# A change to a kernel

A Trainium2 kernel in Tile. Each change is traced through the code before it is run; then its result is given, and at the end why.

## The kernel

This version passes the check below. Parts that the changes do not touch are left out, as marked.

~~~python
from contextlib import ExitStack
import concourse.bass as bass
import concourse.tile as tile
from concourse import mybir
from concourse.masks import make_identity
from concourse._compat import with_exitstack
F32 = mybir.dt.float32
F32R = mybir.dt.float32r
I32 = mybir.dt.int32
U8 = mybir.dt.uint8
AF = mybir.ActivationFunctionType
ALU = mybir.AluOpType
AX = mybir.AxisListType
PSUM = bass.MemoryType.PSUM
P = 128
S = 128
DIM = 512
H = 16
DH = 64
NC = DIM // P
NP = H // 2
NQ = H * DH
WC = 18 * DH
BANKS = (
# ... lines 25 to 27 left out
KEYC = (16 * DH, 0)
VALC = (17 * DH, DH)
QHEADS = (((14, 16),), ((0, 4), (4, 8), (8, 12), (12, 16)))
QCOLS = (((0, 16, 0),), ((0, 16, 2 * DH),))
HQ = S // 2
KC = 3 * HQ
KN = KC + 2
NT = 4
SQ = 32
NS = S // SQ
SCALED = (1, 3)
MB = 2
EPS = 1e-5
NEG = -1e38
BIG = 3e38
NORM2_MIN = 1e-24
ENGINES = {
    mybir.EngineType.PE,
    mybir.EngineType.DVE,
    mybir.EngineType.Activation,
    mybir.EngineType.Pool,
}
@with_exitstack
def tile_two_attention_layers(ctx: ExitStack, tc: tile.TileContext, a, out: bass.AP):
    nc = tc.nc
    x = a["x"]
    B = x.shape[0]
    def pool(name, bufs, **kw):
        return ctx.enter_context(tc.tile_pool(name=name, bufs=bufs, **kw))
    const = pool("const", 1)
    def cons(shape, name, dt=F32):
        return const.tile(shape, dt, tag=name, name=name)
    wts = pool("wts", 1)
    stg = pool("stg", 1)
    p1 = pool("p1", 1)
    p2 = pool("p2", 2)
    p4 = pool("p4", 4)
    ps = pool("s", 5)
# ... lines 66 to 70 left out
    mid = pdr.tile([B, S, DIM], F32, tag="mid", name="mid")
    bias1 = pdr.tile([P, 4, 2, KN], F32, tag="bias1", name="bias1")
    ident = cons([P, P], "ident")
    neghalf = cons([P, 7], "neghalf")
    NB = 2
# ... lines 76 to 90 left out
    masks = (a["mask_BxS_bk0"], a["mask_BxS_bf1"])
    def pow_neghalf(t, n):
        nc.gpsimd.tensor_tensor(t, t, neghalf[:, 0:n], ALU.pow)
    def ln_stats(src, root=True):
        st = p4.tile([P, 6], F32, tag="st", name="st")
        nc.vector.bn_stats(st, src)
        mv = p4.tile([P, 2], F32, tag="mv", name="mv")
        nc.vector.bn_aggr(mv, st)
        rs = p4.tile([P, 1], F32, tag="rs", name="rs")
        if root:
            ln_root((mv, rs))
        return mv, rs
    def ln_root(stats):
        mv, rs = stats[0:2]
        nc.gpsimd.tensor_scalar_add(rs, mv[:, 1:2], EPS)
        pow_neghalf(rs, 1)
    def split_lo(lo, src, hi):
        nc.vector.tensor_tensor(lo, src, hi.bitcast(F32), ALU.subtract)
    def in_both(t, row):
        for m in range(2):
            nc.sync.dma_start(out=t[m * DH : (m + 1) * DH, :], in_=row[:, None])
    def null_bias(L):
        t = p1.tile([P, 4, 2], F32, tag=f"nbias{L}", name="nbias")
        rows = a[names[L][5]].rearrange("(g m t) -> m g t", m=2, t=2)
        for m in range(2):
            with nc.allow_non_contiguous_dma(reason="8 biases, once"):
                nc.sync.dma_start(
                    out=t[m * HQ : (m + 1) * HQ], in_=rows[m].partition_broadcast(HQ)
                )
        return t
    def null_halves(L, col):
        hi, lo = nulls[L]
        nc.vector.tensor_copy(hi, col)
        split_lo(lo, col, hi)
    def prep_layer(L, w, raws):
        g_in, Wq, Wkv = (a[n] for n in names[L][0:3])
        def first():
            w["gin"] = p1.tile([P, NC], F32, tag=f"gin{L}", name="gin")
            with nc.allow_non_contiguous_dma(reason="512 gains, once"):
                nc.sync.dma_start(out=w["gin"], in_=g_in.rearrange("(c p) -> p c", p=P))
            w["wh"] = wts.tile([P, NC, WC], F32R, tag=f"wh{L}", name="wh")
            w["wl"] = wts.tile([P, NC, WC], F32R, tag=f"wl{L}", name="wl")
        def load(c):
            cs = slice(c * P, (c + 1) * P)
            raw = w["raw", c] = raws(c)
            for h0, nh, n0 in QCOLS[L]:
                nc.sync.dma_start(
                    out=raw[:, n0 : n0 + nh * DH], in_=Wq[cs, h0 * DH : (h0 + nh) * DH]
                )
            nk_ = 1 if VALC[L] == KEYC[L] + DH else 2
            for n0, k0 in ((KEYC[L], 0), (VALC[L], DH))[0:nk_]:
                width = 2 * DH // nk_
                nc.sync.dma_start(out=raw[:, n0 : n0 + width], in_=Wkv[cs, k0 : k0 + width])
        def high(c, n0=0, n1=WC):
            nc.scalar.activation(
                w["wh"][:, c, n0:n1], w["raw", c][:, n0:n1], AF.Copy,
                scale=w["gin"][:, c : c + 1],
            )
        def low(c, n0=0, n1=WC):
            nc.vector.scalar_tensor_tensor(
                w["wl"][:, c, n0:n1], w["raw", c][:, n0:n1], w["gin"][:, c : c + 1],
                w["wh"][:, c, n0:n1].bitcast(F32), ALU.mult, ALU.subtract,
            )
        return first, load, high, low
    def prep_out(L, w, raws, held):
        Wo = a[names[L][3]].rearrange("(c p) m -> p c m", p=P)
        tags = ("woh", "wol") if L == 0 else ("wh0", "wl0")
        def first():
            for k, part in enumerate(("woh", "wol")):
                w[part] = wts.tile([P, NP, DIM], F32R, tag=tags[k], name=part)
        def load(m):
            w["rawo", m] = raws(m)
            nc.sync.dma_start(out=w["rawo", m], in_=Wo[:, held * m : held * m + held, :])
        def part(hp):
            return w["rawo", hp // held][:, hp % held, :]
        def high(hp):
            if "woh" not in w:
                first()
            nc.scalar.copy(w["woh"][:, hp, :], part(hp))
        def low(hp):
            split_lo(w["wol"][:, hp, :], part(hp), w["woh"][:, hp, :])
        def gain():
            w["gout"] = p1.tile([P, DIM], F32, tag="gout", name="gout")
            nc.sync.dma_start(out=w["gout"], in_=a[names[L][4]].partition_broadcast(P))
# ... lines 175 to 177 left out
    def by_column(t):
        return t.rearrange("p (c k b) -> p c b k", b=2, k=SQ)
    def columns(t):
        return t.rearrange("p (c b k) -> p c b k", b=2, k=SQ)
    def causal():
        both = p1.tile([P, KC + S], F32, tag="yn", name="causal")
        rows = both[:, KC:]
# ... lines 185 to 194 left out
    def load_bias0(g):
        raw = p1.tile([P, 2, KC], F32, tag=f"o{'hl'[g % 2]}{g // 2}", name="rawb")
        for m in range(2):
            heads = a["fside_16xSxS_0"][4 * g + 2 * m : 4 * g + 2 * m + 2]
            half = slice(m * HQ, (m + 1) * HQ)
            for q, c0, c1 in ((0, 0, HQ), (HQ, HQ, KC)):
                nc.sync.dma_start(
                    out=raw[half, :, c0:c1],
                    in_=heads[:, q : q + HQ, 0 : c1 - c0].rearrange("t q k -> q t k"),
                )
        return raw
    def place_null(out, nb):
        nc.scalar.copy(out[:, :, 0 :: KN - 1], nb[:, :, None].to_broadcast([P, 2, 2]))
    def bias0(raw, hidden, nb, out):
        nc.gpsimd.tensor_tensor(
            raw, raw, hidden[:, None, :].to_broadcast([P, 2, KC]), ALU.add
        )
        for t in range(2):
            nc.scalar.copy(columns(out[:, t, 1 : KC + 1]), by_column(raw[:, t, :]))
        place_null(out, nb)
    def prep_bias1():
        d = {}
        def rows():
            big = wts.tile([P, 7, DIM], F32, tag="wh1", name="rows")
# ... lines 219 to 224 left out
            d["w1"] = wts.tile([P, NC, DIM], F32, tag="wl1", name="w1")
# ... lines 226 to 244 left out
        def null_norm():
            nn = d["nn"] = cons([P, 1], "nn")
            nc.vector.scalar_tensor_tensor(ks2, ks2, 8.0, d["ksc"], ALU.mult, ALU.mult)
            sq = p2.tile([P, DH], F32, tag="sq", name="sq")
            nc.vector.tensor_tensor(sq, nk, nk, ALU.mult)
            nc.vector.tensor_reduce(nn, sq, AX.X, ALU.add)
        def null_root():
            nc.gpsimd.tensor_scalar_max(d["nn"], d["nn"], NORM2_MIN)
            pow_neghalf(d["nn"], 1)
        def null_key():
            col = d["nn"]
            nc.vector.scalar_tensor_tensor(
                col, col, d["q_scale"], d["k_scale"], ALU.mult, ALU.mult
            )
            nc.vector.scalar_tensor_tensor(col, col, 8.0, nkcol, ALU.mult, ALU.mult)
            null_halves(1, col)
        def position():
            posi = d["posi"] = p4.tile([P, 1], I32, tag="posi", name="posi")
            nc.gpsimd.iota(posi, [[0, 1]], base=0, channel_multiplier=1)
        def first():
            d["h"] = p1.tile([P, 2, DIM], F32, tag="work", name="h0")
            h = d["h"][:, 0, :]
            pos = p4.tile([P, 1], F32, tag="pos", name="pos")
            nc.vector.tensor_copy(pos, d["posi"])
            nc.vector.scalar_tensor_tensor(h, d["w0"], pos, d["b0"], ALU.mult, ALU.add)
            d["stats"] = ln_stats(h, root=False)
        def second():
            ps = d["ps"] = ps_tr.tile([P, DIM], F32, tag="tr", name="ps_h1")
            for c in range(NC):
                nc.tensor.matmul(
                    ps, d["hT", 0][:, c, :], d["w1"][:, c, :],
                    start=(c == 0), stop=(c == NC - 1),
                )
        def third():
            d["h"] = p1.tile([P, 2, DIM], F32, tag="work", name="h1")
            h = d["h"][:, 0, :]
            nc.vector.tensor_tensor(h, d["ps"], d["b1"], ALU.add)
            d["stats"] = ln_stats(h, root=False)
        def root():
            ln_root(d["stats"])
        def half(n):
            mv, rs = d["stats"]
            h = d["h"][:, 0, :]
            nc.vector.scalar_tensor_tensor(
                h, h, mv[:, 0:1], d[f"g{n}"], ALU.subtract, ALU.mult
            )
            nc.vector.tensor_scalar(h, h, rs, 0.5, ALU.mult, ALU.mult)
        def tanh():
            nc.scalar.activation(d["h"][:, 1, :], d["h"][:, 0, :], AF.Tanh)
        def silu():
            h, th = (d["h"][:, k, :] for k in range(2))
            nc.vector.scalar_tensor_tensor(h, th, 1.0, h, ALU.add, ALU.mult)
        def turn():
            ps = d["ps"] = ps_tr.tile([P, NC, P], F32, tag="tr", name="ps_hT")
            for c in range(NC):
                nc.tensor.transpose(ps[:, c, :], d["h"][:, 0, c * P : (c + 1) * P], ident)
        def turned(n):
            nc.vector.tensor_copy(d["hT", n], d["ps"])
        def table():
            pst = d["ps"] = ps_tr.tile([H, P], F32, tag="tr", name="ps_table")
            for c in range(NC):
                nc.tensor.matmul(
                    pst, d["w2"][:, c, :], d["hT", 1][:, c, :],
                    start=(c == 0), stop=(c == NC - 1),
                )
        def rows_of_table():
            work = p1.tile([P, 2, DIM], F32, tag="work", name="table")
# ... lines 312 to 314 left out
            scratch = pdr.tile([2, 8, 2 * P], F32, tag="scratch", name="scratch")
# ... lines 316 to 318 left out
            d["raw"] = wts.tile([P, 4, 2, KC], F32, tag="wh1", name="raw_bias")
# ... lines 320 to 329 left out
            d["bias"] = wts.tile([P, 4, 2, KN], F32, tag="wl1", name="bias1")
        def in_order(g):
            for t in range(2):
                nc.scalar.copy(
                    columns(d["bias"][:, g, t, 1 : KC + 1]), by_column(d["raw"][:, g, t, ::-1])
                )
            place_null(d["bias"][:, g], d["nb"][:, g])
            nc.sync.dma_start(out=bias1[:, g], in_=d["bias"][:, g])
        steps = [("", rows), ("", null_norm), ("", null_root), ("", null_key)]
        for n in range(2):
            steps += (
                [("", position), ("DVE", first)] if n == 0
                else [("products", second), ("sums", third)]
            )
            steps += [
                ("", root), ("DVE", half, n), ("ACT", tanh), ("DVE", silu), ("turn", turn),
                ("turned", turned, n),
            ]
        steps += [("products", table), ("sums", rows_of_table)]
        return steps + [("ACT", in_order, m) for m in range(4)]
    mu8s, masked = {}, set()
    def mask_rows(L, b):
        g = b // MB
        if (L, g) not in mu8s:
            mu8 = mu8s[L, g] = p2.tile([P, MB, KC], U8, tag="mu8", name="mu8")
            rows = masks[L][g * MB : (g + 1) * MB]
            nc.sync.dma_start(out=mu8[:, :, HQ:KC], in_=rows.partition_broadcast(P))
            nc.sync.dma_start(out=mu8[:, :, 0:HQ], in_=rows[:, 0:HQ].partition_broadcast(P))
    def mask_row(L, b):
        g = b // MB
        madd = madds[g % 2]
        if (L, g) not in masked:
            masked.add((L, g))
            for k in range(MB):
                nc.gpsimd.tensor_scalar(
                    columns(madd[:, k, 1 : KC + 1]), by_column(mu8s[L, g][:, k]), -NEG, NEG,
                    ALU.mult, ALU.add,
                )
        return madd[:, b % MB, :]
    class Duo:
        def __init__(self, d):
            self.d = d
            self.done = set()
            self.x, self.ps, self.q = {}, {}, {}
        def input(self, part, i):
            if part not in self.x:
                self.x[part] = p1.tile([P, NC, 2, P], F32R, tag=part, name=part)
            return self.x[part][:, :, i, :]
        def direct(self, n, k, chunks=None):
            w = ws[0]
            xh, xl = (self.x[part] for part in ("xh", "xl"))
            passes = ((w["wh"], xh), (w["wl"], xh), (w["wh"], xl))
            steps = chunks or [(4 * k + i) for i in range(4)]
            for i in steps:
                hp, i = divmod(i, 3 * NC)
                c, m = divmod(i, 3)
                if hp == 0 and i == 0:
# ... lines 387 to 389 left out
                    self.ps[n] = pool_.tile([P, 2 - n // 3, 2, P], F32, tag=tag, name="pqT")
# ... lines 391 to 397 left out
        def queries(self, n):
            if n not in self.q:
                self.q[n] = [
                    p1.tile([P, 2, 2, 2, HQ], F32R, tag=f"qT{part}{n}", name="qT")
                    for part in "hl"
                ]
            return self.q[n]
        def parts(self, n):
            for t in self.queries(n):
                yield t.rearrange("p b f m r -> p m (b f) r")[:, 0 : 2 - n // 3]
            yield self.ps[n].rearrange("p m b (f r) -> p m (b f) r", r=HQ)
        def direct_high(self, n):
            hi, _, src = self.parts(n)
            nc.scalar.copy(hi, src)
        def direct_low(self, n):
            hi, lo, src = self.parts(n)
            split_lo(lo, src, hi)
    class Batch:
        def __init__(self, L, b, t):
            self.L, self.b, self.t = L, b, t
            self.w = ws[L]
            self.src = (x if L == 0 else mid)[b]
            self.done = set()
            self.duo = duos[b // 2] if L == 0 else None
            self.ps, self.rn = {}, {}
            self.q, self.pt_q, self.rows = {}, {}, {}
            self.sim, self.s, self.tt, self.turned = {}, {}, {}, {}
            self.oh, self.ol = {}, {}
        def load(self, tag=None):
            self.x = p2.tile([P, DIM], F32, tag=tag or "x", name="x")
            nc.sync.dma_start(out=self.x, in_=self.src)
            if not tag:
                self.load_mask()
        def load_mask(self):
            mask_rows(self.L, self.b)
        def reload(self):
            self.xr = p2.tile([P, DIM], F32, tag="xr", name="xr")
            nc.sync.dma_start(out=self.xr, in_=self.src)
        def stats(self):
            self.st_x = ln_stats(self.x, root=False)
        def root(self):
            ln_root(self.st_x)
            mv, rs = self.st_x
            self.shift = p4.tile([P, 1], F32, tag="shift", name="shift")
            nc.gpsimd.tensor_scalar(self.shift, mv[:, 0:1], rs, -1.0, ALU.mult, ALU.mult)
        def norm(self):
            xn = p2.tile([P, DIM], F32, tag="xn", name="xn")
            o, i = xn, self.x
            if self.t > 3:
                o = o.rearrange("p (c b k) -> p c b k", c=NC, b=NS)
                i = i.rearrange("p (c k b) -> p c b k", c=NC, b=NS)
            nc.scalar.activation(o, i, AF.Identity, bias=self.shift, scale=self.st_x[1])
            self.x = xn
        def turn_x(self):
            if self.t < 4:
                pt = ps_tr.tile([P, NC, P], F32, tag="tr", name="pt_x")
                for c in range(NC):
                    nc.tensor.transpose(pt[:, c, :], self.x[:, c * P : (c + 1) * P], ident)
                self.xT = pt.rearrange("p c (i q) -> p i c q", q=SQ)
                return
            tt = self.tt["x"] = p2.tile([P, NS, NC, SQ], F32, tag="tt", name="tt")
            nc.vector.transpose(
                tt.rearrange("p b c i -> p c b i"),
                self.x.rearrange("p (c b k) -> p c b k", c=NC, b=NS),
            )
        def send_x(self):
            if self.t > 3:
                self.turned["x"] = pdr.tile(
                    [NS, P, NC * SQ], F32, tag=f"turnedx{self.t % 2}", name="turned"
                )
                nc.sync.dma_start(
                    out=self.turned["x"].rearrange("i (k b) n -> (i k) b n", b=NS),
                    in_=self.tt["x"].rearrange("p b c i -> p b (c i)"),
                )
        def fetch_x(self):
            if self.t > 3:
                self.xT = p1.tile([P, NS, NC, SQ], F32, tag="xT", name="xT")
                nc.sync.dma_start(
                    out=self.xT.rearrange("p i c q -> p i (c q)"),
                    in_=self.turned["x"].rearrange("i p n -> p i n"),
                )
        def input(self, part):
            if self.duo:
                return self.duo.input(part, self.b % 2)
            return p1.tile([P, NC, P], F32R, tag=part, name=part)
        def norm_high(self):
            self.xh = self.input("xh")
            nc.scalar.copy(self.by_square(self.xh), self.xT)
        def norm_low(self):
            self.xl = self.input("xl")
            engine = nc.vector if self.t < 4 else nc.gpsimd
            engine.tensor_tensor(
                self.by_square(self.xl), self.xT, self.by_square(self.xh).bitcast(F32),
                ALU.subtract,
            )
        def project(self, n, k, steps=None, columns=None):
# ... lines 494 to 498 left out
            for i in steps or range(e * k, e * k + e):
                if n not in self.ps:
                    self.ps[n] = ps_q.tile([P, nn], F32, tag="q", name="pq")
# ... lines 502 to 507 left out
        def first_query(self, n):
            h0, h1 = QHEADS[self.L][n]
            return BANKS[self.L][n][1] - (h1 - h0) * DH if self.L else 0
        def take(self, n):
            ps = self.ps[n]
            h0, h1 = QHEADS[self.L][n]
            e = self.first_query(n)
            if self.L == 0:
                self.rows[n] = p1.tile([P, (h1 - h0) * DH], F32, tag="q0", name="q")
                nc.scalar.copy(self.rows[n], ps[:, e : e + 2 * DH])
                return
            cols = [e + k * DH for k in range(h1 - h0)]
            if n == 0:
                cols = [KEYC[1]] + cols
                self.rn = p4.tile([P, H + 1], F32, tag="rn", name="rn")
            rn = self.norms(n)
            for k, c in enumerate(cols):
                sq = p2.tile([P, DH], F32, tag="sq", name="sq")
                nc.scalar.activation(
                    sq, ps[:, c : c + DH], AF.Square, accum_out=rn[:, k : k + 1],
                )
        def norms(self, n):
            h0, h1 = QHEADS[1][n]
            return self.rn[:, h0 + (n > 0) : h1 + 1]
        def power(self, n):
            rn = self.norms(n)
            nc.gpsimd.tensor_scalar_max(rn, rn, NORM2_MIN)
            pow_neghalf(rn, rn.shape[1])
        def part(self, columns, n, width):
            e = columns[self.L] - BANKS[self.L][n][0]
            return self.ps[n][:, e : e + width]
        def value(self):
            self.v = p4.tile([P, DH], F32, tag="v", name="v")
            nc.vector.tensor_tensor(self.v, self.part(VALC, 0, DH), nvrow, ALU.subtract)
        def other_value(self):
            self.vx = p4.tile([P, DH], F32, tag="vx", name="vx")
            nc.sync.dma_start(out=self.vx[0:HQ], in_=self.v[HQ:S])
            nc.sync.dma_start(out=self.vx[HQ:S], in_=self.v[0:HQ])
        def key(self):
            self.mx, self.den = (
                p4.tile([P, 4, 2, 2], F32, tag=name, name=name) for name in ("mx", "den")
            )
            self.rd = p4.tile([P, 4, 2, 3], F32, tag="rd", name="rd")
            self.kd = p1.tile([P, 2, DH], F32, tag="kd", name="kd")
            k2 = self.part(KEYC, 0, DH)[:, None, :].to_broadcast([P, 2, DH])
            if self.L == 0:
                nc.vector.tensor_scalar_mul(self.kd, k2, DH**-0.5)
            else:
                nc.vector.scalar_tensor_tensor(
                    self.kd, k2, self.rn[:, 0:1],
                    ks2[:, None, :].to_broadcast([P, 2, DH]), ALU.mult, ALU.mult,
                )
        def scale(self, n):
            h0, h1 = QHEADS[1][n]
            nh = h1 - h0
            e = self.first_query(n)
            rn = self.rn[:, 1 + h0 : 1 + h1]
            self.rows[n] = p1.tile([P, nh * DH], F32, tag=("q0", "q1")[n % 2], name="q")
            nc.vector.tensor_tensor(
                self.rows[n].rearrange("p (h d) -> p h d", d=DH),
                self.ps[n][:, e:].rearrange("p (h d) -> p h d", d=DH),
                rn[:, :, None].to_broadcast([P, nh, DH]),
                ALU.mult,
            )
        def key_T(self):
            self.pk = ps_tr.tile([P, P], F32, tag="tr", name="pt_k")
            nc.tensor.transpose(self.pk, self.kd.rearrange("p t d -> p (t d)"), ident)
        def key_parts(self, t):
            half = slice(t * DH, (t + 1) * DH)
            for k in (self.kh, self.kl):
                yield columns(k[half, t, 1 : S + 1])
            yield by_column(self.pk[half, :])
        def null_part(self, t, k):
            if self.b < NB:
                half = slice(t * DH, (t + 1) * DH)
                to = (self.kh, self.kl)[k][half, t, 0 :: S + 1]
                (nc.vector.tensor_copy if k else nc.scalar.copy)(
                    to, nulls[self.L][k][half].to_broadcast([DH, 2])
                )
        def key_high(self):
            self.kh, self.kl = kbh[self.t % NB], kbl[self.t % NB]
            for t in range(2):
                hi, _, src = self.key_parts(t)
                nc.scalar.copy(hi, src)
                self.null_part(t, 0)
        def key_low(self):
            for t in range(2):
                hi, lo, src = self.key_parts(t)
                split_lo(lo, src, hi)
                self.null_part(t, 1)
        def query_T(self, n):
            m = (QHEADS[self.L][n][1] - QHEADS[self.L][n][0]) // 2
            pt = self.pt_q[n] = ps_tr.tile([P, m, P], F32, tag="tr", name="pt_q")
            for k in range(m):
                nc.tensor.transpose(pt[:, k, :], self.rows[n][:, k * P : (k + 1) * P], ident)
        def query_parts(self, n):
            if self.L == 0:
                for t in self.duo.queries(3):
                    yield t[:, self.b % 2, :, 1, :]
                yield self.pt_q[n].rearrange("p m (f r) -> p (m f) r", r=HQ)
                return
            if n not in self.q:
                part = "hl"[self.t % 2]
                self.q[n] = p1.tile([P, 2, 2, 2, HQ], F32R, tag=f"qT{part}{n}", name="qT")
            for k in range(2):
                yield self.q[n][:, k].rearrange("p f m r -> p m f r")
            yield self.pt_q[n].rearrange("p m (f r) -> p m f r", r=HQ)
        def query_high(self, n):
            hi, _, src = self.query_parts(n)
            nc.scalar.copy(hi, src)
        def query_low(self, n):
            hi, lo, src = self.query_parts(n)
            split_lo(lo, src, hi)
        def mask(self):
            self.mrow = mask_row(self.L, self.b)
        def bias_mask(self, g):
            s = self.s[g] = ps.tile([P, 2, KN], F32, tag="s", name="s")
            nc.gpsimd.tensor_tensor(
                s, self.w["bias", g], self.mrow[:, None, :].to_broadcast([P, 2, KN]), ALU.add,
            )
        def query(self, g, f):
            for k in range(2):
                t = self.duo.q[g][k][:, self.b % 2, f] if self.L == 0 else self.q[g][:, k, f]
                yield t.rearrange("p m r -> p (m r)")
        def logits(self, g):
            sim = self.sim[g] = ps_sim.tile([P, 2 * (KN + 2)], F32, tag="sim", name="sim")
            for f in range(2):
                qh, ql = self.query(g, f)
                kh, kl = (k[:, :, 0 : HQ * (f + 1) + 2] for k in (self.kh, self.kl))
                o = self.of_half(sim, f)
                nc.tensor.matmul(o, qh, kh, start=True, stop=False)
                nc.tensor.matmul(o, qh, kl, start=False, stop=False)
                nc.tensor.matmul(o, ql, kh, start=False, stop=True)
        def of_half(self, sim, f):
            o = sim[:, 0 : 2 * (HQ + 2)] if f == 0 else sim[:, 2 * (HQ + 2) :]
            return o.rearrange("p (t k) -> p t k", t=2)
        def keys(self, f):
            return slice((HQ + 1) * f, HQ + 1 + f * (S + 1))
        def peak(self, g):
            for f in range(2):
                for t in range(2):
                    s = self.s[g][:, t, self.keys(f)]
                    nc.vector.tensor_tensor_reduce(
                        s, self.of_half(self.sim[g], f)[:, t, f : (HQ + 1) * (f + 1)], s, -1.0,
                        BIG, ALU.add, ALU.min, self.mx[:, g, t, f : f + 1],
                    )
        def exps(self, g):
            for f in range(2):
                for t in range(2):
                    s = self.s[g][:, t, self.keys(f)]
                    nc.scalar.activation(
                        s, s, AF.Exp, bias=self.mx[:, g, t, f : f + 1], scale=-1.0,
                        accum_out=self.den[:, g, t, f : f + 1],
                    )
        def recip(self, g):
            den, rd = self.den[:, g], self.rd[:, g]
            nc.vector.reciprocal(rd[:, :, 0:1], den[:, :, 0:1])
            nc.vector.reciprocal(rd[:, :, 1:3], den[:, :, 1:2].to_broadcast([P, 2, 2]))
        def by_scale(self, g):
            return self.L == 1 and g in SCALED
        def weigh_scaled(self, g):
            if self.by_scale(g):
                for f in range(2):
                    for t in range(2):
                        s = self.s[g][:, t, 1 + f * HQ : 1 + HQ + f * S]
                        nc.scalar.activation(s, s, AF.Copy, scale=self.rd[:, g, t, f : f + 1])
        def weigh(self, g):
            if not self.by_scale(g):
                s = self.s[g][:, :, 1 : KC + 1].rearrange("p t (c k) -> p t c k", k=HQ)
                nc.gpsimd.tensor_tensor(
                    s, s, self.rd[:, g, :, :, None].to_broadcast([P, 2, 3, HQ]), ALU.mult
                )
        def turn(self, g):
            h, e = divmod(g, 2)
            if h not in self.tt:
                self.tt[h] = p2.tile([P, 6, 2, 2, SQ], F32, tag="tt", name="tt")
            nc.vector.transpose(
                self.tt[h][:, :, e].rearrange("p b t i -> p t b i"),
                self.s[g][:, :, 1 : KC + 1].rearrange("p t (b k) -> p t b k", k=SQ),
            )
        def send(self, h):
            self.turned[h] = pdr.tile(
                [3, P, 2, 4 * SQ], F32, tag=f"turned{h}{self.t % 2}", name="turned"
            )
            nc.sync.dma_start(
                out=self.turned[h].rearrange("c p b n -> p c (b n)"),
                in_=self.tt[h].rearrange("p (c b) g t i -> p c (b g t i)", b=2),
            )
        def fetch(self, h):
            if h == 0:
                self.pT = p1.tile([P, 3, 4, 4 * SQ], F32, tag="pT", name="pT")
            nc.sync.dma_start(
                out=self.pT[h * HQ : (h + 1) * HQ].rearrange("p c i n -> p (c i) n"),
                in_=self.turned[h].rearrange("c (i k) b n -> (k b) (c i) n", i=NS),
            )
        def values(self):
            self.av = [ps_tr.tile([P, 4, 2, HQ], F32, tag="tr", name="av") for h in range(2)]
            for c in (1, 2, 0):
                for h in range(2):
                    half = slice(h * HQ, (h + 1) * HQ)
                    v = self.v if (c > 1) == (h > 0) else self.vx
                    w = self.pT[half, c].rearrange("p (m i) (g t q) -> p t g m i q", m=2, t=2, q=SQ)
                    for t in range(2):
                        nc.tensor.matmul(
# ... lines 712 to 715 left out
        def by_square(self, o):
            return o.rearrange("p c (i q) -> p i c q", q=SQ)
        def values_high(self, h):
            self.oh[h] = p1.tile([P, 4, 2, HQ], F32R, tag=f"oh{h}", name="oh")
            nc.scalar.activation(self.oh[h], self.av[h], AF.Identity, bias=nvcol)
        def values_low(self, h):
            self.ol[h] = p1.tile([P, 4, 2, HQ], F32R, tag=f"ol{h}", name="ol")
            nc.vector.scalar_tensor_tensor(
                self.ol[h], self.av[h], nvcol, self.oh[h].bitcast(F32), ALU.add, ALU.subtract
            )
        def output(self, c):
            w = self.w
            if c == 0:
                self.y = ps_y.tile([P, DIM], F32, tag="y", name="y")
            oh, ol = (
                o[c // 4][:, c % 4].rearrange("p f r -> p (f r)") for o in (self.oh, self.ol)
            )
            for k, (lhs, rhs) in enumerate(((oh, w["woh"]), (oh, w["wol"]), (ol, w["woh"]))):
                nc.tensor.matmul(
                    self.y, lhs, rhs[:, c, :],
                    start=(c == 0 and k == 0), stop=(c == NP - 1 and k == 2),
                )
        def out_stats(self):
            self.st = ln_stats(self.y, root=False)
        def out_root(self):
            ln_root(self.st)
        def out_norm(self):
            self.yn = p1.tile([P, DIM], F32, tag="yn", name="yn")
            nc.vector.scalar_tensor_tensor(
                self.yn, self.y, self.st[0][:, 0:1], self.w["gout"], ALU.subtract, ALU.mult
            )
        def residual(self):
            nc.vector.scalar_tensor_tensor(
                self.xr, self.yn, self.st[1], self.xr, ALU.mult, ALU.add
            )
        def store(self):
            nc.sync.dma_start(out=(mid if self.L == 0 else out)[self.b], in_=self.xr)
    ws = ({}, {})
    duos = [Duo(d) for d in range(B // 2)]
    items = [[Batch(L, b, L * B + b) for b in range(B)] for L in range(2)]
    def do(item, step):
        if step not in item.done:
            item.done.add(step)
            name, *args = step
            getattr(item, name)(*args)
    def begin():
        w = ws[0]
        raw = wts.tile([P, NC, WC], F32, tag="wh1", name="raw")
        rawo = wts.tile([P, NP, DIM], F32, tag="wl1", name="rawo")
        first, load, high, low = prep_layer(0, w, lambda c: raw[:, c, :])
        outs = prep_out(0, w, lambda m: rawo[:, 4 * m : 4 * m + 4, :], 4)
        duo, pair, more = duos[0], items[0][0:2], items[0][2:4]
        def do_all(which, *steps):
            for step in steps:
                for b in which:
                    do(b, (step,))
        def load_x(which, tag):
            for b in which:
                b.load(tag)
                b.done.add(("load",))
# ... lines 776 to 795 left out
        sq = p2.tile([P, DH], F32, tag="sq", name="sq")
# ... lines 797 to 805 left out
        for c in range(NC):
            if c:
                high(c)
            low(c)
        def direct(n, *steps):
            duo.direct(n, None, [
                3 * NC * hp + 3 * c + m for hp in range(2 - n // 3) for c, m in steps
            ])
# ... lines 814 to 842 left out
        for g in range(4):
            w["bias", g] = wts.tile([P, 2, KN], F32, tag=f"bias{g}", name="bias0")
            bias0(rawb[g], hidden, nb[:, g], w["bias", g])
        return outs
    STEPS = (
        (
# ... lines 849 to 894 left out
            (4.04199, 0, ("out_stats",)), (4.04696, 0, ("out_norm",)),
            (4.05193, 0, ("out_root",)), (4.05691, 0, ("reload",)), (4.06188, 0, ("residual",)),
            (4.06685, 0, ("store",)), (4.07182, 1, ("project", 0, 0)),
            (4.07680, 1, ("project", 0, 1)), (4.08177, 1, ("project", 0, 2)),
            (4.08674, 1, ("take", 0)), (4.09171, 1, ("key",)), (4.10166, 1, ("value",)),
            (4.10663, 1, ("key_T",)), (4.11160, 1, ("key_high",)),
            (4.11166, 1, ("other_value",)), (4.11657, 1, ("key_low",)),
            (4.12155, 1, ("query_T", 0)), (4.12652, 1, ("query_high", 0)),
            (4.13149, 1, ("query_low", 0)), (4.13646, 1, ("bias_mask", 0)),
            (4.14144, 1, ("logits", 0)), (4.14641, 1, ("peak", 0)), (4.15138, 1, ("exps", 0)),
            (4.15635, 1, ("recip", 0)), (4.16133, 1, ("weigh", 0)), (4.16630, 1, ("turn", 0)),
            (4.17127, 1, ("bias_mask", 1)), (4.17624, 1, ("logits", 1)),
            (4.18122, 1, ("peak", 1)), (4.18619, 1, ("exps", 1)), (4.19116, 1, ("recip", 1)),
            (4.19613, 1, ("weigh", 1)), (4.20110, 1, ("turn", 1)), (4.20608, 1, ("send", 0)),
            (4.21105, 1, ("fetch", 0)), (4.21602, 1, ("bias_mask", 2)),
            (4.22099, 1, ("logits", 2)), (4.22597, 1, ("peak", 2)), (4.23094, 1, ("exps", 2)),
            (4.23591, 1, ("recip", 2)), (4.24088, 1, ("weigh", 2)), (4.24586, 1, ("turn", 2)),
            (4.25083, 1, ("bias_mask", 3)), (4.25580, 1, ("logits", 3)),
            (4.26077, 1, ("peak", 3)), (4.26575, 1, ("exps", 3)), (4.27072, 1, ("recip", 3)),
            (4.27569, 1, ("weigh", 3)), (4.28066, 1, ("turn", 3)), (4.28564, 1, ("send", 1)),
            (4.29061, 1, ("fetch", 1)), (4.30055, 1, ("values",)),
            (4.31050, 1, ("values_high", 0)), (4.31547, 1, ("values_low", 0)),
            (4.32044, 1, ("values_high", 1)), (4.32541, 1, ("values_low", 1)),
            (4.33039, 1, ("output", 0)), (4.33536, 1, ("output", 1)),
            (4.34033, 1, ("output", 2)), (4.34530, 1, ("output", 3)),
            (4.35028, 1, ("output", 4)), (4.35525, 1, ("output", 5)),
            (4.36022, 1, ("output", 6)), (4.36519, 1, ("output", 7)),
            (4.37017, 1, ("out_stats",)), (4.37514, 1, ("out_norm",)),
            (4.38011, 1, ("out_root",)), (4.38508, 1, ("reload",)), (4.39006, 1, ("residual",)),
            (4.39503, 1, ("store",)),
        ),
        (
            (7.20000, ("load",)), (7.20818, ("stats",)), (7.21636, ("root",)),
            (7.22455, ("norm",)), (7.23273, ("turn_x",)), (7.24091, ("send_x",)),
            (7.24909, ("fetch_x",)), (7.25727, ("mask",)), (7.26545, ("norm_high",)),
            (7.27364, ("norm_low",)), (7.28182, ("project", 0, 0)),
            (7.29000, ("project", 0, 1)), (7.29818, ("project", 0, 2)), (7.30636, ("take", 0)),
            (7.32273, ("power", 0)), (7.33091, ("key",)), (7.33909, ("value",)),
            (7.34727, ("key_T",)), (7.34909, ("other_value",)), (7.35545, ("key_high",)),
            (7.36364, ("key_low",)), (7.37182, ("scale", 0)), (7.38000, ("query_T", 0)),
            (7.38818, ("query_high", 0)), (7.39636, ("query_low", 0)),
            (7.40455, ("project", 1, 0)), (7.41273, ("project", 1, 1)),
            (7.42091, ("project", 1, 2)), (7.42909, ("take", 1)), (7.43727, ("power", 1)),
            (7.44545, ("scale", 1)), (7.45364, ("query_T", 1)), (7.46182, ("query_high", 1)),
            (7.47000, ("query_low", 1)), (7.47818, ("project", 2, 0)),
            (7.48636, ("project", 2, 1)), (7.49455, ("project", 2, 2)), (7.50273, ("take", 2)),
            (7.51091, ("power", 2)), (7.51909, ("scale", 2)), (7.52727, ("query_T", 2)),
            (7.53545, ("query_high", 2)), (7.54364, ("query_low", 2)),
            (7.55182, ("project", 3, 0)), (7.56000, ("project", 3, 1)),
            (7.56818, ("project", 3, 2)), (7.57636, ("take", 3)), (7.58455, ("power", 3)),
            (7.59273, ("scale", 3)), (7.60091, ("query_T", 3)), (7.60909, ("query_high", 3)),
            (7.61727, ("query_low", 3)), (7.63364, ("bias_mask", 0)), (7.64182, ("logits", 0)),
            (7.65000, ("peak", 0)), (7.65818, ("exps", 0)), (7.66636, ("recip", 0)),
            (7.67455, ("weigh_scaled", 0)), (7.68273, ("weigh", 0)), (7.69091, ("turn", 0)),
            (7.69909, ("bias_mask", 1)), (7.70727, ("logits", 1)), (7.71545, ("peak", 1)),
            (7.72364, ("exps", 1)), (7.73182, ("recip", 1)), (7.74000, ("weigh_scaled", 1)),
            (7.74818, ("weigh", 1)), (7.75636, ("turn", 1)), (7.76455, ("send", 0)),
            (7.77273, ("fetch", 0)), (7.78091, ("bias_mask", 2)), (7.78909, ("logits", 2)),
            (7.79727, ("peak", 2)), (7.80545, ("exps", 2)), (7.81364, ("recip", 2)),
            (7.82182, ("weigh_scaled", 2)), (7.83000, ("weigh", 2)), (7.83818, ("turn", 2)),
            (7.84636, ("bias_mask", 3)), (7.85455, ("logits", 3)), (7.86273, ("peak", 3)),
            (7.87091, ("exps", 3)), (7.87909, ("recip", 3)), (7.88727, ("weigh_scaled", 3)),
            (7.89545, ("weigh", 3)), (7.90364, ("turn", 3)), (7.91182, ("send", 1)),
            (7.92000, ("fetch", 1)), (7.93636, ("values",)), (7.95273, ("values_high", 0)),
            (7.96091, ("values_low", 0)), (7.96909, ("values_high", 1)),
            (7.97727, ("values_low", 1)), (7.98545, ("output", 0)), (7.99364, ("output", 1)),
            (8.00182, ("output", 2)), (8.01000, ("output", 3)), (8.01818, ("output", 4)),
            (8.02636, ("output", 5)), (8.03455, ("output", 6)), (8.04273, ("output", 7)),
            (8.05091, ("out_stats",)), (8.05909, ("out_norm",)), (8.06727, ("out_root",)),
            (8.07545, ("reload",)), (8.08364, ("residual",)), (8.09182, ("store",)),
        ),
    )
    OUT_STEPS = (
        (
            (-1114.32, "high", 7), (-980.40, "high", 2), (-683.58, "high", 0), (-617.27, "high", 1), (-469.49, "low", 7), (-450.74, "low", 2), (-310.34, "high", 6),
            (-265.85, "high", 3), (-240.91, "high", 4),
            (-114.51, "low", 0),
            (-38.67, "low", 1), (-32.66, "high", 5), (68.37, "gain"), (78.53, "low", 3), (109.89, "low", 4),
            (110.17, "low", 5), (114.05, "low", 6),
        ),
        (
            (34.21, "high", 1), (45.26, "high", 2), (48.75, "bias", 0), (52.17, "bias", 2),
            (65.73, "bias", 1), (69.21, "high", 0), (69.96, "low", 2), (70.10, "high", 3),
            (71.27, "low", 3), (71.88, "load", 3), (76.22, "low", 0), (76.64, "low", 1),
            (77.60, "high", 7), (77.98, "low", 7), (80.87, "bias", 3), (82.63, "load", 2),
            (84.80, "high", 4), (86.63, "high", 5), (87.50, "low", 4), (95.09, "high", 6), (97.41, "low", 5), (98.96, "low", 6), (104.32, "gain"), ),
    )
    SPAN = (32.5, 17.0)
    START = (0, B // 2 * SPAN[0] + 106.105)
    ROOM = 0.0
    plan = []
    def at(L, time, f, *args):
        plan.append((START[L] + time, f, *args))
    for d, duo in enumerate(duos):
        for time, i, step in STEPS[0]:
            at(0, (d + time) * SPAN[0], do, duo if i < 0 else items[0][2 * d + i], step)
    for b, item in enumerate(items[1]):
        for time, step in STEPS[1]:
            at(1, (b + time) * SPAN[1], do, item, step)
    with tc.manual_schedule(engines=ENGINES):
        outs = begin()
        for time, name, *args in OUT_STEPS[0]:
            at(0, time, outs[name], *args)
        def with_room(time, steps):
            for kind, f, *args in steps:
                if kind in ("turn", "products"):
                    time += (ROOM - time) % SPAN[0]
                else:
                    time += 0.01 if kind in ("turned", "sums") else 5
                at(0, time, f, *args)
            return time
        time = with_room(5 * SPAN[0], prep_bias1())
        first, load, high, low = prep_layer(
            1, ws[1], lambda c: stg.tile([P, WC], F32, tag="stage", name="raw")
        )
        steps = [("", first)]
        for c in range(NC):
            steps += [
                ("", load, c), ("ACT", high, c), ("DVE", low, c),
            ]
        time = with_room(time, steps)
        assert time < (B // 2 - 1) * SPAN[0]
        def rawo(m):
            held, tag = (p1, "work") if m % 2 else (stg, "stage")
            return held.tile([P, 2, DIM], F32, tag=tag, name="rawo")
        outs1 = prep_out(1, ws[1], rawo, 2)
        for m in range(2):
            at(0, time, outs1["load"], m)
        def bias(g):
            ws[1]["bias", g] = wts.tile([P, 2, KN], F32, tag=f"bias{g}", name="bias")
            nc.sync.dma_start(out=ws[1]["bias", g], in_=bias1[:, g])
        outs1["bias"] = bias
        for time, name, *args in OUT_STEPS[1]:
            at(1, time, outs1[name], *args)
        for _, f, *args in sorted(plan, key=lambda step: step[0]):
            f(*args)
_INS = [
    "x", "fside_16xSxS_0", "cond_64", "mask_BxS_bk0", "mask_BxS_bf1",
# ... lines 1033 to 1038 left out
def kernel(**inputs):
# ... lines 1040 to 1044 left out
    nc = _bacc.Bacc("TRN2", target_bir_lowering=False, num_devices=1)
    arrays, args = {}, {}
    for name in _INS:
        arr = _np.ascontiguousarray(inputs[name])
        arrays[f"in_{name}_dram"] = arr
        args[name] = nc.dram_tensor(
            f"in_{name}_dram", arr.shape, _mybir.dt.from_np(arr.dtype), kind="ExternalInput"
        ).ap()
    out = nc.dram_tensor(
# ... lines 1054 to 1060 left out
~~~

## The check

Each version is built for the chip and then run in the instruction-level simulator with its race detector on. The run must end, and the outputs must be finite and agree with the reference within bounds. A version can fail by a data race, a semaphore race, a deadlock, NaN or inf, wrong values, a read of memory that it has not written, or a refusal by the build. The simulator fills memory that was never written with NaN and refuses most reads of bytes that still belong to an earlier tile. Tile gives a tile its slot at its first write; tiles of one tag take their slots in the order in which the code first writes them, while other ready work may be reordered; a deadlock over slots is found when the kernel is built.

## Change 1, to the kernel above

~~~diff
--- before.py
+++ after.py
@@ -35,7 +35,6 @@
 NT = 4
 SQ = 32
 NS = S // SQ
-SCALED = (1, 3)
 MB = 2
 EPS = 1e-5
 NEG = -1e38
@@ -335,7 +334,7 @@
                 )
             place_null(d["bias"][:, g], d["nb"][:, g])
             nc.sync.dma_start(out=bias1[:, g], in_=d["bias"][:, g])
-        steps = [("", rows), ("", null_norm), ("", null_root), ("", null_key)]
+        steps = [("loads", rows), ("", null_norm), ("", null_root), ("", null_key)]
         for n in range(2):
             steps += (
                 [("", position), ("DVE", first)] if n == 0
@@ -345,7 +344,7 @@
                 ("", root), ("DVE", half, n), ("ACT", tanh), ("DVE", silu), ("turn", turn),
                 ("turned", turned, n),
             ]
-        steps += [("products", table), ("sums", rows_of_table)]
+        steps += [("products", table), ("sums", rows_of_table), ("loads", None)]
         return steps + [("ACT", in_order, m) for m in range(4)]
     mu8s, masked = {}, set()
     def mask_rows(L, b):
@@ -441,7 +440,7 @@
             self.shift = p4.tile([P, 1], F32, tag="shift", name="shift")
             nc.gpsimd.tensor_scalar(self.shift, mv[:, 0:1], rs, -1.0, ALU.mult, ALU.mult)
         def norm(self):
-            xn = p2.tile([P, DIM], F32, tag="xn", name="xn")
+            xn = p1.tile([P, DIM], F32, tag="xn", name="xn")
             o, i = xn, self.x
             if self.t > 3:
                 o = o.rearrange("p (c b k) -> p c b k", c=NC, b=NS)
@@ -455,7 +454,7 @@
                     nc.tensor.transpose(pt[:, c, :], self.x[:, c * P : (c + 1) * P], ident)
                 self.xT = pt.rearrange("p c (i q) -> p i c q", q=SQ)
                 return
-            tt = self.tt["x"] = p2.tile([P, NS, NC, SQ], F32, tag="tt", name="tt")
+            tt = self.tt["x"] = p1.tile([P, NS, NC, SQ], F32, tag="ttx", name="tt")
             nc.vector.transpose(
                 tt.rearrange("p b c i -> p c b i"),
                 self.x.rearrange("p (c b k) -> p c b k", c=NC, b=NS),
@@ -529,10 +528,13 @@
         def norms(self, n):
             h0, h1 = QHEADS[1][n]
             return self.rn[:, h0 + (n > 0) : h1 + 1]
+        def limit(self, n):
+            rn = self.norms(n)
+            nc.vector.tensor_scalar_max(rn, rn, NORM2_MIN)
         def power(self, n):
             rn = self.norms(n)
-            nc.gpsimd.tensor_scalar_max(rn, rn, NORM2_MIN)
-            pow_neghalf(rn, rn.shape[1])
+            nc.scalar.activation(rn, rn, AF.Ln)
+            nc.scalar.activation(rn, rn, AF.Exp, scale=-0.5)
         def part(self, columns, n, width):
             e = columns[self.L] - BANKS[self.L][n][0]
             return self.ps[n][:, e : e + width]
@@ -663,20 +665,11 @@
             den, rd = self.den[:, g], self.rd[:, g]
             nc.vector.reciprocal(rd[:, :, 0:1], den[:, :, 0:1])
             nc.vector.reciprocal(rd[:, :, 1:3], den[:, :, 1:2].to_broadcast([P, 2, 2]))
-        def by_scale(self, g):
-            return self.L == 1 and g in SCALED
-        def weigh_scaled(self, g):
-            if self.by_scale(g):
-                for f in range(2):
-                    for t in range(2):
-                        s = self.s[g][:, t, 1 + f * HQ : 1 + HQ + f * S]
-                        nc.scalar.activation(s, s, AF.Copy, scale=self.rd[:, g, t, f : f + 1])
         def weigh(self, g):
-            if not self.by_scale(g):
-                s = self.s[g][:, :, 1 : KC + 1].rearrange("p t (c k) -> p t c k", k=HQ)
-                nc.gpsimd.tensor_tensor(
-                    s, s, self.rd[:, g, :, :, None].to_broadcast([P, 2, 3, HQ]), ALU.mult
-                )
+            s = self.s[g][:, :, 1 : KC + 1].rearrange("p t (c k) -> p t c k", k=HQ)
+            nc.gpsimd.tensor_tensor(
+                s, s, self.rd[:, g, :, :, None].to_broadcast([P, 2, 3, HQ]), ALU.mult
+            )
         def turn(self, g):
             h, e = divmod(g, 2)
             if h not in self.tt:
@@ -929,39 +922,40 @@
             (7.24909, ("fetch_x",)), (7.25727, ("mask",)), (7.26545, ("norm_high",)),
             (7.27364, ("norm_low",)), (7.28182, ("project", 0, 0)),
             (7.29000, ("project", 0, 1)), (7.29818, ("project", 0, 2)), (7.30636, ("take", 0)),
-            (7.32273, ("power", 0)), (7.33091, ("key",)), (7.33909, ("value",)),
-            (7.34727, ("key_T",)), (7.34909, ("other_value",)), (7.35545, ("key_high",)),
-            (7.36364, ("key_low",)), (7.37182, ("scale", 0)), (7.38000, ("query_T", 0)),
-            (7.38818, ("query_high", 0)), (7.39636, ("query_low", 0)),
-            (7.40455, ("project", 1, 0)), (7.41273, ("project", 1, 1)),
-            (7.42091, ("project", 1, 2)), (7.42909, ("take", 1)), (7.43727, ("power", 1)),
-            (7.44545, ("scale", 1)), (7.45364, ("query_T", 1)), (7.46182, ("query_high", 1)),
+            (7.31273, ("limit", 0)), (7.32273, ("power", 0)), (7.33091, ("key",)),
+            (7.33909, ("value",)), (7.34727, ("key_T",)), (7.34909, ("other_value",)),
+            (7.35545, ("key_high",)), (7.36364, ("key_low",)), (7.37182, ("scale", 0)),
+            (7.38000, ("query_T", 0)), (7.38818, ("query_high", 0)),
+            (7.39636, ("query_low", 0)), (7.40455, ("project", 1, 0)),
+            (7.41273, ("project", 1, 1)), (7.42091, ("project", 1, 2)), (7.42727, ("limit", 1)),
+            (7.42909, ("take", 1)), (7.43727, ("power", 1)), (7.44545, ("scale", 1)),
+            (7.45364, ("query_T", 1)), (7.46182, ("query_high", 1)),
             (7.47000, ("query_low", 1)), (7.47818, ("project", 2, 0)),
-            (7.48636, ("project", 2, 1)), (7.49455, ("project", 2, 2)), (7.50273, ("take", 2)),
-            (7.51091, ("power", 2)), (7.51909, ("scale", 2)), (7.52727, ("query_T", 2)),
-            (7.53545, ("query_high", 2)), (7.54364, ("query_low", 2)),
-            (7.55182, ("project", 3, 0)), (7.56000, ("project", 3, 1)),
-            (7.56818, ("project", 3, 2)), (7.57636, ("take", 3)), (7.58455, ("power", 3)),
-            (7.59273, ("scale", 3)), (7.60091, ("query_T", 3)), (7.60909, ("query_high", 3)),
+            (7.48636, ("project", 2, 1)), (7.49455, ("project", 2, 2)), (7.50091, ("limit", 2)),
+            (7.50273, ("take", 2)), (7.51091, ("power", 2)), (7.51909, ("scale", 2)),
+            (7.52727, ("query_T", 2)), (7.53545, ("query_high", 2)),
+            (7.54364, ("query_low", 2)), (7.55182, ("project", 3, 0)),
+            (7.56000, ("project", 3, 1)), (7.56818, ("project", 3, 2)), (7.57455, ("limit", 3)),
+            (7.57636, ("take", 3)), (7.58455, ("power", 3)), (7.59273, ("scale", 3)),
+            (7.60091, ("query_T", 3)), (7.60909, ("query_high", 3)),
             (7.61727, ("query_low", 3)), (7.63364, ("bias_mask", 0)), (7.64182, ("logits", 0)),
             (7.65000, ("peak", 0)), (7.65818, ("exps", 0)), (7.66636, ("recip", 0)),
-            (7.67455, ("weigh_scaled", 0)), (7.68273, ("weigh", 0)), (7.69091, ("turn", 0)),
-            (7.69909, ("bias_mask", 1)), (7.70727, ("logits", 1)), (7.71545, ("peak", 1)),
-            (7.72364, ("exps", 1)), (7.73182, ("recip", 1)), (7.74000, ("weigh_scaled", 1)),
-            (7.74818, ("weigh", 1)), (7.75636, ("turn", 1)), (7.76455, ("send", 0)),
-            (7.77273, ("fetch", 0)), (7.78091, ("bias_mask", 2)), (7.78909, ("logits", 2)),
-            (7.79727, ("peak", 2)), (7.80545, ("exps", 2)), (7.81364, ("recip", 2)),
-            (7.82182, ("weigh_scaled", 2)), (7.83000, ("weigh", 2)), (7.83818, ("turn", 2)),
+            (7.68273, ("weigh", 0)), (7.69091, ("turn", 0)), (7.69909, ("bias_mask", 1)),
+            (7.70727, ("logits", 1)), (7.71545, ("peak", 1)), (7.72364, ("exps", 1)),
+            (7.73182, ("recip", 1)), (7.74818, ("weigh", 1)), (7.75636, ("turn", 1)),
+            (7.76455, ("send", 0)), (7.77273, ("fetch", 0)), (7.78091, ("bias_mask", 2)),
+            (7.78909, ("logits", 2)), (7.79727, ("peak", 2)), (7.80545, ("exps", 2)),
+            (7.81364, ("recip", 2)), (7.83000, ("weigh", 2)), (7.83818, ("turn", 2)),
             (7.84636, ("bias_mask", 3)), (7.85455, ("logits", 3)), (7.86273, ("peak", 3)),
-            (7.87091, ("exps", 3)), (7.87909, ("recip", 3)), (7.88727, ("weigh_scaled", 3)),
-            (7.89545, ("weigh", 3)), (7.90364, ("turn", 3)), (7.91182, ("send", 1)),
-            (7.92000, ("fetch", 1)), (7.93636, ("values",)), (7.95273, ("values_high", 0)),
-            (7.96091, ("values_low", 0)), (7.96909, ("values_high", 1)),
-            (7.97727, ("values_low", 1)), (7.98545, ("output", 0)), (7.99364, ("output", 1)),
-            (8.00182, ("output", 2)), (8.01000, ("output", 3)), (8.01818, ("output", 4)),
-            (8.02636, ("output", 5)), (8.03455, ("output", 6)), (8.04273, ("output", 7)),
-            (8.05091, ("out_stats",)), (8.05909, ("out_norm",)), (8.06727, ("out_root",)),
-            (8.07545, ("reload",)), (8.08364, ("residual",)), (8.09182, ("store",)),
+            (7.87091, ("exps", 3)), (7.87909, ("recip", 3)), (7.89545, ("weigh", 3)),
+            (7.90364, ("turn", 3)), (7.91182, ("send", 1)), (7.92000, ("fetch", 1)),
+            (7.93636, ("values",)), (7.95273, ("values_high", 0)), (7.96091, ("values_low", 0)),
+            (7.96909, ("values_high", 1)), (7.97727, ("values_low", 1)),
+            (7.98545, ("output", 0)), (7.99364, ("output", 1)), (8.00182, ("output", 2)),
+            (8.01000, ("output", 3)), (8.01818, ("output", 4)), (8.02636, ("output", 5)),
+            (8.03455, ("output", 6)), (8.04273, ("output", 7)), (8.05091, ("out_stats",)),
+            (8.05909, ("out_norm",)), (8.06727, ("out_root",)), (8.07545, ("reload",)),
+            (8.08364, ("residual",)), (8.09182, ("store",)),
         ),
     )
     OUT_STEPS = (
@@ -1000,8 +994,11 @@
                 if kind in ("turn", "products"):
                     time += (ROOM - time) % SPAN[0]
                 else:
-                    time += 0.01 if kind in ("turned", "sums") else 5
-                at(0, time, f, *args)
+                    time += {"turned": 0.01, "sums": 0.01}.get(kind, 7)
+                if f:
+                    at(0, time, f, *args)
+                if kind == "loads":
+                    time += 30
             return time
         time = with_room(5 * SPAN[0], prep_bias1())
         first, load, high, low = prep_layer(
@@ -1009,9 +1006,10 @@
         )
         steps = [("", first)]
         for c in range(NC):
-            steps += [
-                ("", load, c), ("ACT", high, c), ("DVE", low, c),
-            ]
+            steps += [("loads", load, c)]
+            for k in range(3):
+                part = (c, 6 * k * DH, 6 * k * DH + 6 * DH)
+                steps += [("ACT", high, *part), ("DVE", low, *part)]
         time = with_room(time, steps)
         assert time < (B // 2 - 1) * SPAN[0]
         def rawo(m):
~~~

### Trace

1. The diff, hunk by hunk.
   - `SCALED` is removed.
   - `prep_bias1` steps: `rows` becomes kind "loads", and a `("loads", None)` entry is added.
   - `norm`: tag `xn` moves from `p2` to `p1` (one slot).
   - `turn_x`: its staging tile becomes tag `ttx` in `p1`, apart from `tt` in `p2`.
   - New `limit(n)`: a VectorE max over `self.norms(n)` in place. `power` becomes two ScalarE activations, Ln and Exp, on the same columns.
   - `by_scale` and `weigh_scaled` are removed, and `weigh` is unconditional.
   - `STEPS[1]`: `limit` entries are added and `weigh_scaled` entries removed.
   - `with_room`: the spacing goes from 5 to 7, with an extra 30 after "loads", and a None function is skipped.
   - Layer 1 weight preparation: `high` and `low` run in three column pieces.

2. Removed names. Does any printed line still call `by_scale`, `weigh_scaled` or `SCALED`? `do` resolves names through `getattr(item, name)`, and the new `STEPS[1]` has no `weigh_scaled`. The printed part of `STEPS[0]` has none either. For g = 1 the order is `recip` 7.73182, `weigh` 7.74818, `turn` 7.75636. `weigh` reads `self.rd[:, g, :, :, None]` as [P, 2, 3] broadcast over HQ = 64, and `recip` fills columns 0 and 1:3. Columns 1 to 192 of `s` are scaled before `turn` reads them. Operands are SBUF, which GpSimd may use.

3. Column pieces. `part = (c, 6*k*DH, 6*k*DH + 6*DH)` gives k=0: 0..384, k=1: 384..768, k=2: 768..1152. WC is 18*64 = 1152, so the whole row is covered. `high` for a piece comes before `low` for it, and `low` reads `w["wh"][:, c, n0:n1]` over the same piece. For c = 1 the one `stage` slot is loaded after all six readers of c = 0 in plan order. The pieces leave no gap.

4. Times. Start 162.5; `rows` is at 169.5 and time then becomes 199.5. `null_norm` 206.5, `null_root` 213.5, `null_key` 220.5, `position` 227.5, `first` 234.5, then `root`, `half`, `tanh` and `silu` up to 262.5. `turn` rounds up to 292.5, `turned` 292.51, `second` 325, `third` 325.01, silu 353.01, turn 357.5, `table` 390, `rows_of_table` 390.01. The None entry adds 7 and then 30, giving 427.01. The four `in_order` steps end at 455.01, and `first` is at 462.01. Each c adds 7 + 30 + 42 = 79, so the end is 778.01.

5. Does `assert time < (B // 2 - 1) * SPAN[0]` hold? B = 64 gives 31*32.5 = 1007.5, which is enough; B = 32 gives 487.5, which is not. B comes from `x.shape[0]`, and no printed line fixes it. The old end was 410.01, so the passing version only says B is at least 28. This stays a possible refusal that cannot be settled here. The None entry itself is guarded by `if f:`.

6. `xn` with one slot. The only printed reader is `turn_x` of the same item. In layer 1, `norm` is at 7.22455 and `turn_x` at 7.23273, while the next item is a whole 1.0 later. A second `norm` waits only on the earlier item's `turn_x`, on TensorE or VectorE, which does not itself need the second `norm`. In layer 0 the steps are partly left out (`begin`, first lines of `STEPS[0]`), so they are not judged. No cycle shows in printed lines.

7. `ttx` with one slot. The writer is `turn_x` at 7.23273 and the reader `send_x` at 7.24091, a DMA, before the next item's `turn_x`. Space: `xn` loses 512*4 = 2048 bytes per partition, and `ttx` adds 4*4*32*4 = 2048. The sum is unchanged.

8. New `power`. Ln then Exp with scale -0.5 gives n^-0.5. Both are in place on an SBUF slice of `rn` and on ScalarE, which is legal. The Trainium skill (ScalarE: Activation LUTs) names a set holding both exp and ln; table loads cost only time. Exp's error is small against the rest. For n = 0 the order is `take` 7.30636, `limit` 7.31273, `power` 7.32273, `key` 7.33091, which is sound.

9. Is the order the same for n = 1, 2, 3? The list has `(7.42727, ("limit", 1)), (7.42909, ("take", 1)), (7.43727, ("power", 1))`, so `limit` is earlier than `take`. For n = 2 it is 7.50091 against 7.50273, and for n = 3 it is 7.57455 against 7.57636. `plan` is sorted by time, and one item's steps share the same (b + time)*17 factor, so every item runs `limit` 1..3 before `take` 1..3.

10. Which columns does it touch? `norms(1)` has h0, h1 = 4, 8 and returns `self.rn[:, 4 + 1 : 9]`, columns 5..8. Who wrote them? `take(0)` makes `self.rn` as a new [P, 17] tile in `p4` and writes, through `accum_out=rn[:, k : k + 1]`, k = 0..4 of `norms(0)`, columns 0..4. `limit(0)` and `power(0)` stay in 0..4. Columns 5..8 are first written by `take(1)`, after `limit(1)`. The middle lines of `take` are printed, and no other writer of `rn` appears.

11. Could dependency tracking move `take(1)` ahead of `limit(1)`? No: `limit(1)` is emitted first, and both write the same columns, so the later write is kept after it. For b = 0 the slot is fresh and `nc.vector.tensor_scalar_max(rn, rn, NORM2_MIN)` reads bytes no instruction has written. From the fifth item on, the slot holds an earlier tile's norms, also refused. `take(1)` overwrites afterwards, so final values would be close to right with the clamp lost, but the read itself comes first.

12. Weighing. The certain fault is the read of columns 5..8 of `rn` by `limit(1)` in the first layer 1 item, repeated for n = 2 and 3. The length assert on an unprinted B would come first if B were small, and it is only possible. A NaN produced by that same read is the other name for the event, but the unwritten read is met first. The forecast is a refused read of unwritten memory.

Verdict before the run: it reads memory that it has not written, or goes out of bounds (chance of passing: 5 in 100).

### Result

The version read memory that it had not written, or went out of bounds.

~~~text
RuntimeError: Attempt to read data for sbuf tensor rn_17396 (id: 2423) accessed memory that's uninitialized
~~~

## Trying a fix

Steps 9 to 11 found it: `rn_17396` in the message is a tile named `rn`, the one that `limit(1)` reads at 7.42727 before `take(1)` at 7.42909. The entries for n = 2 and 3 slip likewise. Each limit needs a time between its `take` and its `power`.

~~~diff
--- before.py
+++ after.py
@@ -928,13 +928,13 @@
             (7.38000, ("query_T", 0)), (7.38818, ("query_high", 0)),
             (7.39636, ("query_low", 0)), (7.40455, ("project", 1, 0)),
-            (7.41273, ("project", 1, 1)), (7.42091, ("project", 1, 2)), (7.42727, ("limit", 1)),
+            (7.41273, ("project", 1, 1)), (7.42091, ("project", 1, 2)), (7.43545, ("limit", 1)),
             (7.42909, ("take", 1)), (7.43727, ("power", 1)), (7.44545, ("scale", 1)),
             (7.45364, ("query_T", 1)), (7.46182, ("query_high", 1)),
             (7.47000, ("query_low", 1)), (7.47818, ("project", 2, 0)),
-            (7.48636, ("project", 2, 1)), (7.49455, ("project", 2, 2)), (7.50091, ("limit", 2)),
+            (7.48636, ("project", 2, 1)), (7.49455, ("project", 2, 2)), (7.50909, ("limit", 2)),
             (7.50273, ("take", 2)), (7.51091, ("power", 2)), (7.51909, ("scale", 2)),
             (7.52727, ("query_T", 2)), (7.53545, ("query_high", 2)),
             (7.54364, ("query_low", 2)), (7.55182, ("project", 3, 0)),
-            (7.56000, ("project", 3, 1)), (7.56818, ("project", 3, 2)), (7.57455, ("limit", 3)),
+            (7.56000, ("project", 3, 1)), (7.56818, ("project", 3, 2)), (7.58273, ("limit", 3)),
             (7.57636, ("take", 3)), (7.58455, ("power", 3)), (7.59273, ("scale", 3)),
             (7.60091, ("query_T", 3)), (7.60909, ("query_high", 3)),
~~~

The plan is sorted by time, so `take`, `limit`, `power` now follow one another for every n: 7.42909, 7.43545, 7.43727, then 7.50273, 7.50909, 7.51091 and 7.57636, 7.58273, 7.58455. Every column is written before the maximum reads it. No tile or slot is added, so space is unchanged. The remaining risk is a fault that the first one hid, in the Ln and Exp accuracy or in the left-out steps; it looks small. Chance of passing: 91 in 100.

The patched version passed the check.

The pass confirms the order `take`, `limit`, `power` for n = 1, 2 and 3, and it cures the fault; the patched version was not run on a chip. It adds no order beyond what the data needs, since each maximum has to wait for its own sums, and gives up no part of the change. The three moved times ran together, so none is proven alone. No other printed place needs mending.

## Why change 1 failed

`plan` is sorted by time, so the times in `STEPS[1]` fix the order in which the steps are emitted, whatever the names suggest. A step that works in place on `norms(n)` has to follow `take(n)`, its first writer. Before the change the maximum stood inside `power`, whose time is after `take` for every n, so no separate time could put it too early.

On a chip (not run), `take` overwrites the stale columns, so ordinary norms would survive. A squared norm below `NORM2_MIN` would reach Ln unclamped, and zero would give no finite scale. Whether the test's inputs contain one is not shown.

The trace in hindsight. The forecast was right, and for the real cause. Steps 9 and 10 decided it: the times of `limit` and `take` compared for each n, then columns 5 to 8 traced to `take(1)`. The schedule end of 778.01, the earlier 410.01, the bound of 28 on B and the equal 2048 bytes of `xn` and `ttx` all recount. The doubt in step 5 is settled: the simulator was reached, so the assert held, which needs B of at least 50; the patched version keeps the same assert. The single slots of `xn` and `ttx` passed as well. Step 6 left layer 0 open on left-out lines, and step 5 rested on the unprinted B.

To carry over. When a step is split out of another in a time-sorted plan, compare its time with the producer's for every index, not just the first, and check which instruction first writes the exact columns it reads in place.
